# A change to a kernel

A Trainium2 kernel in raw Bass. Each change is traced through the code before it is run; then its result is given, and at the end why.

## The inputs

From the reference program:

~~~python
kernel_name = 'mk_seq_preln_d1_jaxref_r4_775e1c'
~~~

The reference program's inputs, by name, type and shape:

~~~text
L0_attn_x: float32 [16, 512, 256]
L0_attn_alpha: float32 []
L0_attn_Wq: float32 [256, 256]
L0_attn_bq: float32 [256]
L0_attn_Wk: float32 [256, 256]
L0_attn_bk: float32 [256]
L0_attn_Wv: float32 [256, 256]
L0_attn_bv: float32 [256]
L0_attn_W_o: float32 [16, 16, 16]
L0_attn_Wfc: float32 [256, 256]
L0_attn_bfc: float32 [256]
L0_ffn_W1: float32 [8, 256, 512]
L0_ffn_b1: float32 [8, 512]
L0_ffn_W3: float32 [8, 256, 512]
L0_ffn_b3: float32 [8, 512]
L0_ffn_W2: float32 [8, 512, 256]
L0_ffn_b2: float32 [8, 256]
L0_ffn_Wg: float32 [256, 8]
L0_ffn_bg: float32 [8]
L0_ffn_Wf: float32 [256, 256]
L0_ffn_bf: float32 [256]
~~~

## The kernel

This version passes the check below. Parts that the changes do not touch are left out, as marked.

~~~python
import numpy as np
import concourse.bass as bass
from concourse import mybir
from contextlib import ExitStack
F32 = mybir.dt.float32
F16 = mybir.dt.float16
BF16 = mybir.dt.bfloat16
I32 = mybir.dt.int32
U32 = mybir.dt.uint32
U16 = mybir.dt.uint16
ALU = mybir.AluOpType
ACT = mybir.ActivationFunctionType
AX = mybir.AxisListType
P = 128
B, S, D, H, HD = 16, 512, 256, 16, 16
MAX_W, MIN_W = 120, 24
HALF_MAX = MAX_W // 2
NT = S // P
NC = D // P
PAIRS = H // 2
Q = 64
NK = S // Q
ROUNDS = 2 * NK
# ... lines 24 to 27 left out
NE, HID, TOPK = 8, 512, 2
# ... lines 29 to 33 left out
META = 8
M_TOKEN, M_GATES, M_FIRST = 0, 2, 6
ROW = 2 * D + META
# ... lines 37 to 47 left out
N_MATS, MAT = 3, NC * HID
# ... lines 49 to 52 left out
def exists(b):
    return 0 <= b < B
def wait(eng, sem, value):
    if value <= 0:
        return
    eng.wait_ge(sem, value)
def wait_on_tick(nc, pool, tick, column, sem, value):
    if isinstance(value, int) and value <= 0:
        return
    pool.wait_ge(sem, value)
    nc.gpsimd.tensor_tensor(tick[:, column:column + 1], tick[:, NB:NB + 1], tick[:, NB:NB + 1], ALU.add)
LEAD_BATCHES = 2
FIRST_STEP, LAST_STEP = -1, B + 2
JOB_SLOTS = {0: ("V", 1, 0), 1: ("V", 1, 1), 2: ("T", 3, 0), 3: ("T", 3, 1), 4: ("D", -1, 0), 5: ("D", -1, 1), 6: ("QK", 3, 0),
             7: ("R", -2, 0), 9: ("QK", 3, 1), 10: ("G", -1, 0), 11: ("G", -1, 1), 12: ("QK", 3, 2), 13: ("M", 1, 0),
             14: ("G", -1, 2), 15: ("QK", 3, 3)}
def shared_bank_jobs():
# ... lines 70 to 73 left out
    for i in range(FIRST_STEP, LAST_STEP + 1):
        for n in sorted(JOB_SLOTS):
            stage, ahead, k = JOB_SLOTS[n]
# ... lines 77 to 97 left out
def loaded_expert(i):
    return (i + 1) // 2 if i % 2 and 0 <= (i + 1) // 2 < NE else None
def split_expert(i):
    return i // 2 if i % 2 == 0 and 0 <= i // 2 < NE else None
def stored_expert(i):
    return (i - 1) // 2 if i % 2 and 0 <= (i - 1) // 2 < NE else None
# ... lines 104 to 107 left out
def build_setup(nc, io, keep):
    with ExitStack() as ctx:
        def sb(name, shape, dt=F32):
            return ctx.enter_context(nc.sbuf_tensor(name, shape, dt))
        def sem(name):
            return ctx.enter_context(nc.semaphore(name))
# ... lines 114 to 142 left out
        s_w2 = [sem(f"s_w2in{p}") for p in range(2)]
        s_w2f = [sem(f"s_w2fst{p}") for p in range(2)]
        s_b2c = sem("s_b2c")
        s_b2, s_b2a, s_b2p, s_id, s_wt, s_wtc, s_wf, s_wfc, s_wcc, s_bias = (
            sem(n) for n in ("s_b2", "s_b2a", "s_b2p", "s_id", "s_wt", "s_wtc", "s_wfp", "s_wfc", "s_wcc", "s_bias"))
        s_ld, s_wo, s_wz, s_mag, s_all, s_iota, s_exp, s_exped, s_wc, s_flu = (
            sem(n) for n in ("s_ld", "s_wo", "s_wz", "s_mag", "s_all", "s_iota", "s_exp", "s_exped", "s_wc", "s_flu"))
# ... lines 150 to 152 left out
        def _(sp):
# ... lines 154 to 163 left out
            for n, dst in (("bfc", keep["bfc_row"]), ("bf", keep["bf_row"])):
                sp.dma_start(dst[:], io[n].rearrange("(a n) -> a n", a=1).to_broadcast([P, D])).then_inc(s_ld, 16)
            sp.dma_start(keep["bg_row"][:], io["bg"].rearrange("(a n) -> a n", a=1).to_broadcast([P, 8])).then_inc(s_ld, 16)
            sp.dma_start(keep["wg"][:], io["Wg"].rearrange("(c p) n -> p c n", p=P)).then_inc(s_ld, 16)
            sp.dma_start(last2[:], io["x"][:, S - 2:S, :]).then_inc(s_ld, 16)
            sp.dma_start(alpha[:], io["alpha"].to_broadcast([P, 1])).then_inc(s_ld, 16)
            for k in range(2):
                sp.dma_start(first2[:, k:k + 1], io["x"][0:1, S - 2 + k, 0:1].to_broadcast([P, 1])).then_inc(s_ld, 16)
# ... lines 172 to 174 left out
            for h in range(H):
                p0, e, half, seg = HD * (h % PAIRS), h % 2, h // 2 % 2, h // 4 % 2
# ... lines 177 to 182 left out
        def _(pool):
# ... lines 184 to 207 left out
            nc.gpsimd.partition_all_reduce(fluct_all[:], fluct[:], P, bass.bass_isa.ReduceOp.add).then_inc(s_all, 1)
        @block.scalar
        def _(act):
# ... lines 211 to 217 left out
            def copy_transposed(e):
                act.wait_ge(s_wt, e + 1)
                nc.scalar.activation(w2_t[e % 2][:], p_w2t[:, e % 2], ACT.Copy).then_inc(s_wtc, 1)
# ... lines 221 to 223 left out
            for e in range(NE):
# ... lines 225 to 229 left out
                nc.scalar.activation(w2f[e % 2][:], p_w2f[:, e % 2], ACT.Copy).then_inc(s_wfc, 1)
# ... lines 231 to 279 left out
        def _(dve):
# ... lines 281 to 287 left out
            nc.vector.memset(keep["fill_rows"][:, :, 2 * D:2 * D + 2].bitcast(I32), NOWHERE)
            dve.wait_ge(s_b2, 48)
            nc.vector.tensor_copy(b2_all[:], b2_t[:, :, :, None].to_broadcast([P, NC, NE, P])).then_inc(s_b2a, 1)
            for p in range(2):
                nc.vector.memset(keep["v"][p][:], 1.0)
            nc.vector.memset(keep["ks"][0][:], M_SCALE)
            dve.wait_ge(s_ld, LOADS)
            dve.drain()
            for k, n in enumerate(("q", "k", "v")):
                nc.vector.tensor_reduce(out=mag[:, k:k + 1], in_=w_in[n][:], axis=AX.XY, op=ALU.max, apply_absolute_value=True)
            for k in range(2):
                last = nc.vector.tensor_reduce(out=mag[:, M_BQ + k:M_BQ + k + 1], in_=b_cols[:, NC * k:NC * k + NC],
                                               axis=AX.X, op=ALU.max, apply_absolute_value=True)
            for k in range(2):
                last = nc.vector.tensor_reduce(out=mag[:, M_EB + NE * k:M_EB + NE * k + NE], in_=keep["b13"][:, k], axis=AX.X, op=ALU.max,
# ... lines 303 to 306 left out
            nc.vector.tensor_tensor(last2[:, 0, :], last2[:, 1, :], last2[:, 0, :], ALU.subtract)
            nc.vector.tensor_copy(sg[:, 0:1], alpha[:])
            nc.vector.tensor_tensor(first2[:, 0:1], first2[:, 1:2], first2[:, 0:1], ALU.subtract)
            dve.drain()
            nc.vector.tensor_reduce(out=fluct[0:B, :], in_=last2[:, 0, :], axis=AX.X, op=ALU.add,
                                    apply_absolute_value=True).then_inc(s_flu, 1)
            nc.vector.tensor_reduce(out=first2[:, 1:2], in_=first2[:, 0:1], axis=AX.X, op=ALU.max,
# ... lines 314 to 317 left out
            nc.vector.tensor_scalar(dist[Q:P, :], dist[Q:P, :], float(Q), None, ALU.add)
            nc.vector.tensor_copy(bv_wide[:], bv_cols[:, :, None].to_broadcast([P, NC, P]))
# ... lines 320 to 325 left out
            nc.vector.tensor_scalar(sg[:, 2:3], sg[:, 1:2], 1.0, None, ALU.add)
# ... lines 327 to 329 left out
            nc.vector.tensor_scalar(sg[:, 3:4], fluct_all[:], 1.0 / (B * D), None, ALU.mult)
            dve.drain()
            nc.vector.tensor_tensor(sg[:, 3:4], sg[:, 3:4], first2[:, 1:2], ALU.subtract)
            dve.drain()
            nc.vector.scalar_tensor_tensor(sg[:, 4:5], sg[:, 3:4], sg[:, 2:3], first2[:, 1:2], ALU.mult, ALU.add).then_inc(s_exp, 1)
# ... lines 335 to 337 left out
            for k in range(2):
                nc.vector.scalar_tensor_tensor(mag_all[:, M_BQ + k:M_BQ + k + 1], mag_all[:, M_WQ + k:M_WQ + k + 1], float(D),
                                               mag_all[:, M_BQ + k:M_BQ + k + 1], ALU.mult, ALU.add)
# ... lines 341 to 357 left out
            nc.vector.scalar_tensor_tensor(keep["unscale"][:, 3:4], mag_pow[:, M_BQ:M_BQ + 1], 1.0 / float(np.sqrt(HD)),
                                           mag_pow[:, M_BK:M_BK + 1], ALU.mult, ALU.mult)
            for k, n in enumerate(("q", "k", "v")):
                nc.vector.tensor_scalar(keep[f"w{n}_hi"][:], w_in[n][:], mag_inv[:, k:k + 1], None, ALU.mult)
            dve.drain()
            for k, n in enumerate(("q", "k", "v")):
                nc.vector.scalar_tensor_tensor(keep[f"w{n}_lo"][:], w_in[n][:], mag_inv[:, k:k + 1], keep[f"w{n}_hi"][:],
                                               ALU.mult, ALU.subtract)
            dve.wait_ge(s_exped, 2)
            nc.vector.tensor_scalar(sg[:, 6:7], sg[:, 5:6], 1.0, None, ALU.add)
# ... lines 368 to 370 left out
            nc.vector.tensor_scalar(sg[:, 7:8], sg[:, 6:7], float(MAX_W - MIN_W), float(MIN_W), ALU.mult, ALU.add)
# ... lines 372 to 376 left out
            nc.vector.tensor_tensor(keep["bfc_row"][:], p_w2t[:, 1, 1, 0:D], keep["bfc_row"][:], ALU.add)
            dve.drain()
def build_attention(nc, io, keep):
    with ExitStack() as ctx:
        def sb(name, shape, dt=F32):
            return ctx.enter_context(nc.sbuf_tensor(name, shape, dt))
        def pb(name, shape, dt=F32):
            return ctx.enter_context(nc.psum_tensor(name, shape, dt))
        def sem(name):
            return ctx.enter_context(nc.semaphore(name))
        xt = [sb(f"xt{p}", [P, NT, D]) for p in range(2)]
        xn = sb("xn", [P, NT, D])
# ... lines 389 to 395 stand in the diff
        qk_hi = sb("qk_hi", [P, 4, S], F16)
        qk_lo = sb("qk_lo", [P, 4, S], F16)
        probs = [sb(f"probs{p}", [P, 4, WIN]) for p in range(3)]
        out_t = sb("out_t", [P, 2, S])
        att_t = sb("att_t", [P, S])
# ... lines 401 to 403 left out
        m_rows = sb("m_rows", [Q, P], F16)
# ... lines 405 to 409 left out
        mv2 = sb("mv2", [P, NT, 2])
        rs2, var2 = sb("rs2", [P, NT]), sb("var2", [P, NT])
        lg, ge, gates = sb("lg", [P, NT, NE]), sb("ge", [P, NT, NE]), sb("gates", [P, NT, NE])
        gm, gs = sb("gm", [P, NT]), sb("gs", [P, NT])
        gw = [sb(f"gw{j}", [P, NT]) for j in range(TOPK)]
# ... lines 415 to 421 stand in the diff
        unscale = keep["unscale"]
        cnt_i, cnt_f = sb("cnt_i", [P, NE], I32), sb("cnt_f", [P, NE])
        first_f, fill_f = sb("first_f", [P, NE + 1]), sb("fill_f", [P, NE])
        mags, w_pow = sb("mags", [P, NE, N_MATS]), sb("w_pow", [P, NE, N_MATS])
        bound = sb("bound", [P, 2, NE])
        s_tab, s_mags, s_fill = sem("s_tab"), sem("s_mags"), sem("s_fill_first")
        w_mat = sb("w_mat", [P, N_MATS, MAT])
        w_hi, w_lo = sb("w_hi", [P, N_MATS, MAT], F16), sb("w_lo", [P, N_MATS, MAT], F16)
        w_sum = sb("w_sum", [P, N_MATS])
        w_mag, w_all, w_inv = sb("w_mag", [P, N_MATS]), sb("w_all", [P, N_MATS]), sb("w_inv", [P, N_MATS])
        w_rows = sb("w_rows", [P, P, N_MATS])
        s_magw, s_magr, s_wsum = sem("s_magw"), sem("s_magr"), sem("s_wsum")
        s_wld, s_wmag, s_wall, s_winv, s_whi, s_wlo, s_wst = (
            sem(n) for n in ("s_wld", "s_wmag", "s_wall", "s_winv", "s_whi", "s_wlo", "s_wst"))
# ... lines 436 to 438 left out
        p_sh = pb("p_sh", [P, 2, 512])
        mag_dram = nc.dram_tensor("mag_dram", [NE, P, N_MATS], F32, kind="Internal").ap()
        qk_dram = nc.dram_tensor("qk_dram", [2, 2, 2, D, S], F16, kind="Internal").ap()
        s_x = [sem(f"s_x{p}") for p in range(2)]
        s_xres = sem("s_xres")
        s_stage = [sem(f"s_stage{w}") for w in range(2)]
        s_stack = [[sem(f"s_stack{gk}{p}") for p in range(2)] for gk in range(2)]
        s_mrow = sem("s_mrow")
        s_x2st, s_scat = sem("s_x2st"), sem("s_scat")
        s_lg, s_ge, s_ch, s_xo = sem("s_lg"), sem("s_ge"), sem("s_ch"), sem("s_xo")
        s_mv1, s_rs1, s_xn = sem("s_mv1"), sem("s_rs1"), sem("s_xn")
        s_mv2, s_rs2, s_x2n = sem("s_mv2"), sem("s_rs2"), sem("s_x2n")
        s_full = [sem(f"s_full{p}") for p in range(2)]
        s_free = [sem(f"s_free{p}") for p in range(2)]
        s_xh, s_qk = sem("s_xh"), sem("s_qk")
        s_sc, s_mx = sem("s_sc"), sem("s_mx")
        s_st, s_pr, s_pv = sem("s_st"), sem("s_pr"), sem("s_pv")
        s_placed = sem("s_placed")
        s_att, s_res, s_hi2, s_lo2 = sem("s_att"), sem("s_res"), sem("s_hi2"), sem("s_lo2")
        s_taken = sem("s_taken")
        block = ctx.enter_context(nc.Block())
        STACK_DMAS = 12
        MROW_DMAS = 4
        HALF = PAIRS // 2
# ... lines 463 to 468 stand in the diff
            def load_residual(b):
                taken(sp, s_free, "D", b - 1, 1)
                sp.dma_start(x_res[:], io["x"][b].rearrange("(t p) d -> p t d", p=P)).then_inc(s_xres, 16)
            def stage(b, w):
# ... lines 473 to 493 stand in the diff
                    p0 = Q * e + 3 * HD
                    for half in range(2):
                        sp.dma_start(qs[b % 2][p0:p0 + 1, HALF * half:HALF * half + HALF, :].rearrange("a g (k q) -> a (g k) q", q=Q),
                                     m_rows[Q // 2 * e:Q // 2 * e + Q // 2, Q * half:Q * half + Q]).then_inc(s_mrow, 16)
            def store(b):
                sp.wait_ge(s_xo, b + 1)
                sp.dma_start(io["out"][b].rearrange("(t p) d -> p t d", p=P), x2[:]).then_inc(s_x2st, 16)
            load_x(0)
            load_x(1)
            for b in range(LEAD_BATCHES):
                stage(b, 0)
# ... lines 505 to 530 stand in the diff
                        sp.dma_start(keep["w_first"][part][:], io["w_split"][0, part].rearrange("p (k c) -> p k c", k=N_MATS)).then_inc(s_mags, 16)
                    sp.dma_start(mags[:], io["w_mags"].rearrange("e p k -> p e k")).then_inc(s_mags, 16)
            sp.wait_ge(s_tab, 1)
            fill(nc, sp, io, keep, 0, s_fill)
            sp.wait_ge(s_x2st, 16 * B)
            sp.wait_ge(s_fill, 16)
        @block.gpsimd
        def _(pool):
            def rstd(var, rs):
                return nc.gpsimd.tensor_tensor(rs[:], var[:], keep["neg_half"][:], ALU.pow)
            def norm(b):
                pool.wait_ge(s_mv1, b + 1)
                wait(pool, s_xn, b)
                rstd(var1, rs1)
                pool.drain()
                nc.gpsimd.tensor_tensor(shift1[:], less1[:], rs1[:], ALU.mult).then_inc(s_rs1, 1)
            def split_qk(b, k):
                taken(pool, s_free, "QK", b, k)
# ... lines 549 to 555 stand in the diff
                nc.gpsimd.tensor_copy(words[:, :, M_TOKEN:M_TOKEN + 2].bitcast(I32)[:, :, 0], keep["token"][:])
                nc.gpsimd.tensor_copy(gate_words[:, :, 0], gw[0][:])
                nc.gpsimd.tensor_copy(gate_words[:, :, 1], gw[1][:])
                nc.gpsimd.tensor_copy(words[:, :, M_FIRST:M_FIRST + 2].bitcast(F32)[:, :, 0], first[0][:])
                pool.drain()
                for t in range(1, NT):
                    nc.gpsimd.tensor_tensor(runs[:, t + 1, :], runs[:, t, :], ranks[:, 1, t, :], ALU.add)
                    pool.drain()
                nc.gpsimd.tensor_tensor(pos[:], ranks[:, 0], runs[:, 0:NT, :], ALU.add)
                pool.drain()
                nc.gpsimd.tensor_copy(runs[:, 0, :], runs[:, NT, :])
                nc.gpsimd.tensor_tensor(pos[:], pos[:], keep["region_row"][:, None, :].to_broadcast([P, NT, NE]), ALU.add)
                nc.gpsimd.tensor_scalar(keep["token"][:], keep["token"][:], float(S), 0.0, ALU.add, ALU.add)
                pool.drain()
                for j in range(TOPK):
                    nc.gpsimd.tensor_tensor(pick2[:], one[j][:], pos[:], ALU.mult)
                    pool.drain()
                    for half in (4, 2):
                        nc.gpsimd.tensor_tensor(pick2[:, :, 0:half], pick2[:, :, 0:half], pick2[:, :, half:2 * half], ALU.add)
# ... lines 575 to 596 stand in the diff
            def second_norm(b):
                pool.wait_ge(s_mv2, b + 1)
# ... lines 599 to 605 stand in the diff
                    split_qk(b, k)
            norm(2)
            for i in STEPS:
                if exists(i + 2) and i > FIRST_STEP:
# ... lines 610 to 623 stand in the diff
                    second_norm(i - 1)
                if exists(i - 2):
                    place(i - 2)
                if exists(i):
# ... lines 628 to 639 stand in the diff
            def norm(b):
                act.wait_ge(s_rs1, b + 1)
                filled(act, s_full, "T", b - 1, 1)
                for t in range(NT):
                    last = nc.scalar.activation(xn[:, t, :], xt[b % 2][:, t, :], ACT.Identity, bias=shift1[:, t:t + 1], scale=rs1[:, t:t + 1])
                last.then_inc(s_xn, 1)
            def transposed_hi(b, c):
# ... lines 647 to 650 left out
                nc.scalar.activation(xh[b % 2][:, c, :], p_sh[:, bank, :], ACT.Copy).then_inc(s_xh, 1)
            def scaled_qk(b, k):
                bank, _, full = job("QK", b, k)
                wait(act, s_qk, 4 * b + k - 3)
                wait(act, s_stage[k // 2], 32 * b)
# ... lines 656 to 660 left out
            def scaled_values(b, k):
                if k == 0:
                    wait(act, s_pv, ROUNDS * (b - 2))
                bank, _, full = job("V", b, k)
                act.wait_ge(s_full[bank], full)
                nc.scalar.activation(v[b % 3][:, 4 * k:4 * k + 4, :, 0:HD].rearrange("p j u d -> p (j u) d"),
                                     p_sh[:, bank, :].rearrange("p (n d) -> p n d", d=HD), ACT.Copy, scale=unscale[:, 2:3]).then_inc(s_free[bank], 1)
            def exps(b, n):
                r = ROUNDS * b + n
                lo, hi, _ = window(n % NK)
                act.wait_ge(s_st, r + 1)
                wait(act, s_pv, r - 2)
# ... lines 673 to 675 left out
            def maxima(b):
                bank, _, full = job("M", b, 0)
                act.wait_ge(s_full[bank], full)
                wait(act, s_mrow, 16 * MROW_DMAS * b)
                nc.scalar.activation(m_rows[:], p_sh[0:Q, bank, 0:P], ACT.Copy, scale=-1.0 / M_SCALE).then_inc(s_free[bank], 1)
            def gate_operand(b, c):
                bank, _, full = job("G", b, c)
                act.wait_ge(s_full[bank], full)
# ... lines 684 to 691 stand in the diff
                if k < 2:
                    act.dma_start(w_mat[:, k, :].rearrange("p (c h) -> p c h", c=NC),
                                  io[("W1", "W3")[k]][e].rearrange("(c p) h -> p c h", p=P)).then_inc(s_wld, 16)
                else:
                    act.dma_start(w_mat[:, k, :], io["w2f"][e]).then_inc(s_wld, 16)
            def spread_magnitudes(e, k):
# ... lines 698 to 700 left out
                else:
                    act.wait_ge(s_magw, 16 * e + 16)
                    wait(act, s_wsum, e)
                    act.dma_start(w_rows[:], mag_dram[e].rearrange("(a q) k -> a q k", a=1).to_broadcast([P, P, N_MATS])).then_inc(s_magr, 16)
            def squares(e, k):
                if k == 0:
                    act.wait_ge(s_wld, 48 * e + 48)
                    wait(act, s_wst, 48 * e)
                nc.scalar.activation(w_hi[:, k, :], w_mat[:, k, :], ACT.Square, accum_out=w_mag[:, k:k + 1]).then_inc(s_wmag, 1)
            def scaled_weights(e, k):
# ... lines 711 to 713 left out
                nc.scalar.activation(w_mat[:, k, :], w_mat[:, k, :], ACT.Copy, scale=w_inv[:, k:k + 1])
                act.drain()
                nc.scalar.activation(w_hi[:, k, :], w_mat[:, k, :], ACT.Copy).then_inc(s_whi, 1)
            def copy_ranks(b):
                bank, _, full = job("R", b, 0)
                act.wait_ge(s_full[bank], full)
                wait(act, s_placed, b)
                nc.scalar.activation(ranks[:].rearrange("p a t e -> p (a t e)"), p_sh[:, bank, 0:2 * NT * NE], ACT.Copy).then_inc(s_free[bank], 1)
# ... lines 722 to 724 left out
            for b in range(LEAD_BATCHES):
                norm(b)
# ... lines 727 to 730 left out
            for i in STEPS:
                for n in range(ROUNDS):
                    if exists(i):
                        exps(i, n)
                    if exists(i + 3) and n == 0:
                        norm(i + 3)
                    if exists(i + 1):
# ... lines 738 to 741 left out
                    if exists(i + 3):
# ... lines 743 to 746 left out
                    if exists(i - 2):
                        if n == 1:
                            gate_exp(i - 2)
                        if n == 7:
                            copy_ranks(i - 2)
                    if exists(i - 1):
                        if n in (10, 11):
                            gate_operand(i - 1, n - 10)
# ... lines 755 to 763 stand in the diff
                        if n in (0, 2):
                            spread_magnitudes(split_expert(i), n // 2)
                        if n in (10, 13, 14):
                            scaled_weights(split_expert(i), (10, 13, 14).index(n))
        @block.vector
        def _(dve):
            def over_experts(x):
                return x[:, :, None].to_broadcast([P, NT, NE])
# ... lines 772 to 774 left out
            def stats(st, mv, var, s_mv):
# ... lines 776 to 779 left out
                nc.vector.tensor_scalar(var[:], mv[:, :, 1], EPS, X_SCALE ** -2, ALU.add, ALU.mult).then_inc(s_mv, 1)
            def normalise(dst, x, mv, rs):
                for t in range(NT):
                    last = nc.vector.tensor_scalar(dst[:, t, :], x[:, t, :], mv[:, t, 0:1], rs[:, t:t + 1], ALU.subtract, ALU.mult)
                return last
            def first_stats(b):
# ... lines 786 to 789 left out
                wait(dve, s_rs1, b)
                nc.vector.tensor_scalar(less1[:], mv1[:, :, 0], -1.0, None, ALU.mult)
                nc.vector.tensor_scalar(var1[:], mv1[:, :, 1], EPS, X_SCALE ** -2, ALU.add, ALU.mult).then_inc(s_mv1, 1)
# ... lines 793 to 795 left out
            def transposed_lo(b, c):
                bank, _, _ = job("T", b, c)
                dve.wait_ge(s_xh, 2 * b + c + 1)
                nc.vector.tensor_tensor(xl[b % 2][:, c, :], p_sh[:, bank, :], xh[b % 2][:, c, :],
                                        ALU.subtract).then_inc(s_free[bank], 1)
            def magnitudes(e):
                dve.wait_ge(s_magr, 16 * e + 16)
                nc.vector.tensor_reduce(out=w_sum[:], in_=w_rows[:].rearrange("p q k -> p k q"), axis=AX.X, op=ALU.max).then_inc(s_wsum, 1)
            def weight_scales(e):
                dve.wait_ge(s_wall, e + 1)
                nc.vector.tensor_scalar(w_inv[:], w_all[:], W_TINY, None, ALU.max)
# ... lines 807 to 812 left out
            def row_max(r):
                b, gk, k = r // ROUNDS, r % ROUNDS // NK, r % NK
                lo, hi, _ = window(k)
                if r % ROUNDS == 0:
                    filled(dve, s_full, "M", b - 2, 0)
                dve.wait_ge(s_sc, r + 1)
                maxes = mx[:, b % 2, 0:Q].rearrange("p (e s k) -> p e s k", e=2, k=NK)[:, :, 2 * gk:2 * gk + 2, k]
                nc.vector.tensor_reduce(out=maxes, in_=p_max[:, :, 0:2 * WIN].rearrange("p e (s w) -> p e s w", s=2)[:, :, :, 0:hi - lo],
                                        axis=AX.X, op=ALU.max).then_inc(s_mx, 1)
            def take_out(b, gk):
                if gk == 0:
                    filled(dve, s_full, "D", b - 1, 1)
                dve.wait_ge(s_pv, ROUNDS * b + NK * gk + NK)
                for half in range(2):
                    nc.vector.transpose(out_t[:, half, :], p_out[:, half, :]).then_inc(s_taken, 1)
            def divide(b, gk):
                dve.drain()
                blocks = out_t[:].rearrange("p h (c r) -> p h c r", r=32)
                nc.vector.reciprocal(sums[:], blocks[:, :, :, HD])
                dve.drain()
                nc.vector.tensor_tensor(att_t[:].rearrange("p (c h d) -> p h c d", h=2, d=HD), blocks[:, :, :, 0:HD],
                                        sums[:, :, :, None].to_broadcast([P, 2, S // 32, HD]), ALU.mult)
                dve.drain()
                nc.vector.transpose(att[:, gk, :], att_t[:]).then_inc(s_att, 1)
            def residual(b, k):
                if k == 0:
                    dve.wait_ge(s_res, b + 1)
                    wait(dve, s_x2st, 16 * b)
                bank, _, full = job("D", b, k)
                dve.wait_ge(s_full[bank], full)
                nc.vector.tensor_tensor(x2[:, 2 * k:2 * k + 2, :], p_sh[:, bank, :].rearrange("p (t d) -> p t d", t=2),
                                        x_res[:, 2 * k:2 * k + 2, :], ALU.add).then_inc(s_free[bank], 1)
            def second_norm(b):
                dve.wait_ge(s_rs2, b + 1)
# ... lines 847 to 852 stand in the diff
                nc.vector.scalar_tensor_tensor(lg[:], p_sh[:, bank, 0:NT * NE].rearrange("p (t e) -> p t e", t=NT), 1.0 / X_SCALE,
                                               keep["bg_row"][:, None, :].to_broadcast([P, NT, NE]), ALU.mult, ALU.add).then_inc(s_free[bank], 1)
                dve.drain()
                nc.vector.tensor_reduce(out=gm[:], in_=lg[:], axis=AX.X, op=ALU.max)
                dve.drain()
                nc.vector.tensor_tensor(lg[:], lg[:], over_experts(gm), ALU.subtract).then_inc(s_lg, 1)
            def softmax_gates(b):
                dve.wait_ge(s_ge, b + 1)
                nc.vector.tensor_reduce(out=gs[:], in_=ge[:], axis=AX.X, op=ALU.add)
# ... lines 862 to 865 left out
            def choose(b, j):
                dve.drain()
                if j == 0:
                    wait(dve, s_placed, b)
                nc.vector.tensor_reduce(out=gw[j][:], in_=gates[:], axis=AX.X, op=ALU.max)
# ... lines 871 to 873 left out
                nc.vector.tensor_tensor(pick[:], one[j][:], keep["expert_row"][:, None, :].to_broadcast([P, NT, NE]), ALU.mult)
                dve.drain()
                nc.vector.tensor_reduce(out=first[j][:], in_=pick[:], axis=AX.X, op=ALU.max)
# ... lines 877 to 879 left out
                if j == 0:
                    nc.vector.scalar_tensor_tensor(gates[:], one[0][:], -2.0, gates[:], ALU.mult, ALU.add)
                else:
                    nc.vector.tensor_tensor(chosen[:], one[0][:], one[1][:], ALU.add).then_inc(s_ch, 1)
            def expert_tables():
                dve.wait_ge(s_placed, B)
                table = keep["table"]
                counts = keep["runs"][:, 0, :]
                nc.vector.tensor_scalar(cnt_i[:], counts, float(FT - 1), None, ALU.add)
                nc.vector.memset(first_f[:], 0.0)
                nc.vector.scalar_tensor_tensor(fill_f[:], keep["expert_row"][:], float(REGION), counts, ALU.mult, ALU.add)
                dve.drain()
                nc.vector.tensor_scalar(cnt_i[:], cnt_i[:], FT.bit_length() - 1, None, ALU.logical_shift_right)
                nc.vector.tensor_scalar(table[:, T_FILL, :], fill_f[:], -float(REGION), None, ALU.add)
# ... lines 894 to 897 left out
                for e in range(NE):
                    nc.vector.tensor_tensor(first_f[:, e + 1:e + 2], first_f[:, e:e + 1], cnt_f[:, e:e + 1], ALU.add)
                    dve.drain()
                nc.vector.tensor_copy(table[:, T_FIRST, :], first_f[:, 0:NE]).then_inc(s_tab, 1)
            def expert_scales():
# ... lines 903 to 906 left out
                for k in range(2):
                    nc.vector.scalar_tensor_tensor(bound[:, k, :], mags[:, :, k], BOUND, keep["b_mag"][:, k, :], ALU.mult, ALU.add)
# ... lines 909 to 928 left out
            for i in STEPS:
                for n in range(ROUNDS):
                    r = max_round(i, n)
                    if r is not None:
                        row_max(r)
                    if exists(i + 3):
                        if n in (3, 4):
                            transposed_lo(i + 3, n - 3)
                    if exists(i - 2):
# ... lines 938 to 941 left out
                    if exists(i - 1):
# ... lines 943 to 948 left out
                        if n == 7:
                            dve.drain()
                            part_stats(x2, st2, range(NT))
                            stats(st2, mv2, var2, s_mv2)
                    if exists(i):
                        if n == 9:
                            take_out(i, 0)
                        if n == 10:
                            divide(i, 0)
# ... lines 958 to 963 stand in the diff
                        if n == 5:
                            magnitudes(split_expert(i))
                        if n == 8:
                            weight_scales(split_expert(i))
                    if exists(i + 4):
# ... lines 969 to 976 left out
        def _(pe):
            def shared(stage, b, k):
                bank, free, _ = job(stage, b, k)
                wait(pe, s_free[bank], free)
                return bank
            def transposes(stage, b, c, src, ready):
                bank = shared(stage, b, c)
                if c == 0:
                    pe.wait_ge(ready, b + 1)
                for t in range(NT):
                    last = nc.tensor.transpose(p_sh[:, bank, P * t:P * t + P], src[:, t, P * c:P * c + P], keep["ident"][:])
                last.then_inc(s_full[bank], 1)
            def project(b, k):
# ... lines 990 to 995 left out
                for j, (w, x) in enumerate(terms):
# ... lines 997 to 1000 left out
            def values(b, k):
                terms = [(xh, keep["wv_hi"]), (xh, keep["wv_lo"]), (xl, keep["wv_hi"])]
                bank = shared("V", b, k)
                for j in range(4):
                    q0 = Q * (4 * k + j)
                    for term, (x, w) in enumerate(terms):
                        for c in range(NC):
                            for half in range(2):
                                last = nc.tensor.matmul(p_sh[Q * half:Q * half + Q, bank, P * j:P * j + P], x[b % 2][:, c, q0:q0 + Q],
                                                        w[:, c, P * half:P * half + P], start=(term == 0 and c == 0),
                                                        stop=(term == 2 and c == NC - 1), tile_position=(0, Q * half), skip_group_check=True)
                last.then_inc(s_full[bank], 1)
            def masked_scores(scores, n, left, right, depth):
                gk, k = n // NK, n % NK
                lo, hi, off = window(k)
                for e in range(2):
                    for half in range(2):
                        out = scores[Q * half:Q * half + Q, e, 0:2 * WIN].rearrange("p (s w) -> p s w", s=2)[:, :, 0:hi - lo]
                        nc.tensor.matmul(out, keep["ident_bf"][Q * e:Q * e + Q, Q * e:Q * e + Q],
                                         keep["mask"][Q * e:Q * e + Q, None, off:off + hi - lo].to_broadcast([Q, 2, hi - lo]), start=True,
                                         stop=False, tile_position=(Q * e, Q * half), skip_group_check=True)
                for s in range(2):
                    for e in range(2):
                        for half in range(2):
                            pr, rows_of = HALF * half + 2 * gk + s, slice(Q * e, Q * e + depth)
                            last = nc.tensor.matmul(scores[Q * half:Q * half + Q, e, WIN * s:WIN * s + hi - lo],
                                                    left[rows_of, pr, Q * k:Q * k + Q], right[rows_of, pr, lo:hi], start=False, stop=True,
                                                    tile_position=(Q * e, Q * half), skip_group_check=True)
                return last
            def score_for_max(r):
                b, n = r // ROUNDS, r % ROUNDS
                if n % NK == 0:
                    pe.wait_ge(s_stack[n // NK][b % 2], 16 * STACK_DMAS * (b // 2 + 1))
                wait(pe, s_mx, r)
                masked_scores(p_max, n, qs[b % 2], ks[b % 2], 3 * HD).then_inc(s_sc, 1)
            def score_for_exp(b, n):
                if n == 0:
                    pe.wait_ge(s_mrow, 16 * MROW_DMAS * (b + 1))
                wait(pe, s_pr, ROUNDS * b + n)
                masked_scores(p_exp, n, ks[b % 2], qs[b % 2], 3 * HD + 1).then_inc(s_st, 1)
            def weigh_values(r):
                b, gk, k = r // ROUNDS, r % ROUNDS // NK, r % NK
                lo, hi, _ = window(k)
                if r % ROUNDS == 0:
                    for j in range(2):
                        taken(pe, s_free, "V", b, j)
                if k == 0:
                    wait(pe, s_taken, 2 * (2 * b + gk))
                pe.wait_ge(s_pr, r + 1)
                for g in range(4):
                    for half in range(2):
                        rows_of = slice(Q * half, Q * half + Q)
                        last = nc.tensor.matmul(p_out[32 * g:32 * g + 32, half, lo:hi], v[b % 3][rows_of, k, 4 * gk + g, :],
                                                probs[r % 3][rows_of, g, 0:hi - lo], start=(k == 0), stop=(k == NK - 1),
                                                tile_position=(Q * half, 32 * g), skip_group_check=True)
                last.then_inc(s_pv, 1)
            def transpose_max(b):
                bank = shared("M", b, 0)
                pe.wait_ge(s_mx, ROUNDS * b + ROUNDS)
# ... lines 1060 to 1121 left out
    def sb(name, shape, dt=F32):
        return ctx.enter_context(nc.sbuf_tensor(name, shape, dt))
    keep = {"ident": sb("ident", [P, P]), "ident_h": sb("ident_h", [P, P], F16), "bf_row": sb("bf_row", [P, D]),
            "runs": sb("runs", [P, NT + 1, NE]), "expert_row": sb("expert_row", [P, NE]), "tick": sb("tick", [P, NB + 1])}
    return keep
def build_attention_kept(nc, ctx, keep):
    def sb(name, shape, dt=F32):
        return ctx.enter_context(nc.sbuf_tensor(name, shape, dt))
# ... lines 1130 to 1146 left out
    keep["qs"] = [sb(f"qs{p}", [P, PAIRS, S], F16) for p in range(2)]
    keep["ks"] = [sb(f"ks{p}", [P, PAIRS, S], F16) for p in range(2)]
    keep["v"] = [sb(f"v{p}", [P, NK, H // 2, 2 * HD]) for p in range(3)]
    keep["mx"] = sb("mx", [P, 2, P])
def build_experts(nc, io, kept):
    with ExitStack() as ctx:
        def sb(name, shape, dt=F32):
            return ctx.enter_context(nc.sbuf_tensor(name, shape, dt))
        def pb(name, shape, dt=F32):
            return ctx.enter_context(nc.psum_tensor(name, shape, dt))
        def sem(name):
            return ctx.enter_context(nc.semaphore(name))
# ... lines 1159 to 1174 left out
        s_w = [sem(f"s_w{e}") for e in range(NE)]
        s_fill, s_rows, s_t, s_tc, s_meta = sem("s_fill"), sem("s_rows"), sem("s_t"), sem("s_tc"), sem("s_meta")
        s_h, s_t1, s_t3, s_p, s_silu, s_hi, s_lo = (sem(n) for n in ("s_h13", "s_t1", "s_t3", "s_prod", "s_silu", "s_hhi", "s_hlo"))
        s_y, s_yb, s_yw, s_sc = sem("s_y"), sem("s_yb"), sem("s_yw"), sem("s_ysc")
        s_next = sem("s_next")
# ... lines 1180 to 1188 left out
        def _(sp):
            def weights(e):
                for part in range(2):
                    sp.dma_start(w[e][part][:], io["w_split"][e, part].rearrange("p (k c) -> p k c", k=N_MATS)).then_inc(s_w[e], 16)
# ... lines 1193 to 1259 left out
        def _(act):
            def copy_parts(g):
                act.wait_ge(s_t, g + 1)
                act.wait_ge(s_h, 4 * g)
                for c in range(NC):
                    nc.scalar.activation(xt[0][:, c, :], p_t[:, 0, c, :], ACT.Copy).then_inc(s_tc, 1)
            copy_parts(0)
            def body(e, j, g):
                for m in range(KC + 1):
# ... lines 1269 to 1273 left out
                    if m >= 1:
# ... lines 1275 to 1280 left out
                        nc.scalar.activation(h[0][:, k, :], hf[k % 2][:], ACT.Copy, scale=kept["h_scale"][:, e:e + 1]).then_inc(s_hi, 1)
                copy_parts(g + 1)
                act.wait_ge(s_sc, 64 * g)
                for b in range(NB):
                    if b % 2 == 0:
                        act.wait_ge(s_yb, 2 * g + b // 2 + 1)
                    nc.scalar.activation(yw[:, b, :], y[:, b, :], ACT.Copy, scale=gate[:, b:b + 1]).then_inc(s_yw, 1)
            tiles(act, body)
        @block.vector
        def _(dve):
# ... lines 1291 to 1295 left out
            def next_words():
                dve.drain()
                nc.vector.tensor_copy(meta_next[:], tile_rows[:, :, 2 * D:ROW]).then_inc(s_next, 1)
# ... lines 1299 to 1310 left out
            def split(e, g, k):
                dve.wait_ge(s_hi, 4 * g + (k + 1))
                nc.vector.scalar_tensor_tensor(h[1][:, k, :], hf[k % 2][:], kept["h_scale"][:, e:e + 1], h[0][:, k, :],
                                               ALU.mult, ALU.subtract).then_inc(s_lo, 1)
            def body(e, j, g):
                for m in range(KC):
                    dve.wait_ge(s_h, 4 * g + (m + 1))
                    dve.wait_ge(s_silu, 4 * g + max(m - 1, 0))
                    nc.vector.tensor_scalar(t3[m % 2][:], p_h[:, m % 2, 1, :], kept["undo13"][:, 1, e:e + 1], kept["b13"][:, 1, e, m:m + 1],
                                            ALU.mult, ALU.add).then_inc(s_t3, 1)
# ... lines 1321 to 1331 left out
                for k in range(2):
                    nc.vector.scalar_tensor_tensor(y[:, 2 * k:2 * k + 2, :], p_y[:, k], kept["undo2"][:, e:e + 1],
                                                   kept["b2_rows"][:, e, None, :].to_broadcast([P, 2, D]), ALU.mult, ALU.add).then_inc(s_yb, 1)
            tiles(dve, body)
        @block.gpsimd
        def _(pool):
            def body(e, j, g):
                pool.drain()
                pool.wait_ge(s_meta, g + 1)
                for b in range(NB):
                    wait_on_tick(nc, pool, kept["tick"], b, s_yw, 4 * g + (b + 1))
                    nc.gpsimd.indirect_dma_start(out=io["out"].rearrange("b s d -> (b s) d"), out_offset=bass.IndirectOffsetOnAxis(
                        ap=meta[:, b, M_TOKEN:M_TOKEN + 2].bitcast(I32), axis=0), in_=yw[:, b, :], in_offset=None,
                        bounds_check=TOKENS - 1, oob_is_err=False, compute_op=ALU.add).then_inc(s_sc, 16)
# ... lines 1346 to 1350 left out
    def sb(name, shape, dt=F32):
        return ctx.enter_context(nc.sbuf_tensor(name, shape, dt))
# ... lines 1353 to 1361 left out
def build_program(nc, io):
    io = dict(io)
    io["routed"] = nc.dram_tensor("routed", [NE * REGION, ROW], U16, kind="Internal").ap()
    io["w2f"] = nc.dram_tensor("w2f_scratch", [NE, P, MAT], F32, kind="Internal").ap()
    io["w_split"] = nc.dram_tensor("w_split", [NE, 2, P, N_MATS * MAT], F16, kind="Internal").ap()
    io["w_mags"] = nc.dram_tensor("w_mags", [NE, P, N_MATS], F32, kind="Internal").ap()
# ... lines 1368 to 1379 left out
def kernel(**inputs):
# ... lines 1381 to 1385 left out
    arrays, io = {}, {}
    for name, given in _INS.items():
# ... lines 1388 to 1399 left out
        io[name] = nc.dram_tensor(f"in_{name}", a.shape, _mybir.dt.from_np(a.dtype), kind="ExternalInput").ap()
    io["out"] = nc.dram_tensor("out_0", [B, S, D], _mybir.dt.float32, kind="ExternalOutput").ap()
# ... lines 1402 to 1404 left out
~~~

## The check

Each version is built for the chip and then run in the instruction-level simulator with its race detector on. The run must end, and the outputs must be finite and agree with the reference within bounds. A version can fail by a data race, a semaphore race, a deadlock, NaN or inf, wrong values, a read of memory that it has not written, or a refusal by the build. The simulator fills memory that was never written with NaN and refuses most reads of bytes that still belong to an earlier tile.

## Change 1, to the kernel above

~~~diff
--- before.py
+++ after.py
@@ -389,7 +389,7 @@
         x_res = sb("x_res", [P, NT, D])
         x2 = sb("x2_sb", [P, NT, D])
         x2n = sb("x2n", [P, NT, D])
-        rows = [sb(f"rows{p}", [P, NT, ROW], F16) for p in range(2)]
+        rows = [sb(f"rows{p}", [P, NT, ROW], F16) for p in range(3)]
         xh = [sb(f"xh{p}", [P, NC, S], F16) for p in range(2)]
         xl = [sb(f"xl{p}", [P, NC, S], F16) for p in range(2)]
         qf = sb("qf", [P, 4, S])
@@ -415,7 +415,7 @@
         one = [sb(f"one{j}", [P, NT, NE]) for j in range(TOPK)]
         pick, pick2, pos = sb("pick", [P, NT, NE]), sb("pick2", [P, NT, NE]), sb("pos", [P, NT, NE])
         chosen = sb("chosen", [P, NT, NE], BF16)
-        slots = [sb(f"slots{p}", [P, TOPK, NT], I32) for p in range(2)]
+        slots = [sb(f"slots{p}", [P, TOPK, NT], I32) for p in range(3)]
         slot = sb("slot", [P, NT])
         ranks, first = sb("ranks", [P, 2, NT, NE]), [sb(f"first{j}", [P, NT]) for j in range(TOPK)]
         qs, ks, v, mx = keep["qs"], keep["ks"], keep["v"], keep["mx"]
@@ -463,6 +463,9 @@
         STEPS = range(FIRST_STEP, LAST_STEP + 1)
         @block.sync
         def _(sp):
+            def after_round(i, n):
+                if exists(i):
+                    sp.wait_ge(s_st, ROUNDS * i + n + 1)
             def load_x(b):
                 wait(sp, s_xn, b - 1)
                 sp.dma_start(xt[b % 2][:], io["x"][b].rearrange("(t p) d -> p t d", p=P)).then_inc(s_x[b % 2], 16)
@@ -473,21 +476,23 @@
                 sp.wait_ge(s_qk, 4 * b + 2 * w + 2)
                 for part, src in enumerate((qk_hi, qk_lo)):
                     sp.dma_start(qk_dram[b % 2, part, w].rearrange("(m p) s -> p m s", p=P), src[:, 2 * w:2 * w + 2, :]).then_inc(s_stage[w], 16)
-            def stack(b, gk):
+            def stack(b, gk, w):
+                dst = (qs, ks)[w][b % 2]
                 wait(sp, s_st, ROUNDS * (b - 2) + NK * gk + NK)
-                for w, (dst, parts) in enumerate(((qs, (0, 1, 0)), (ks, (0, 0, 1)))):
-                    sp.wait_ge(s_stage[w], 32 * (b + 1))
-                    for e in range(2):
-                        for term, part in enumerate(parts):
-                            p0 = Q * e + HD * term
-                            src = qk_dram[b % 2, part, w].rearrange("(g e d h s) t -> g e d h (s t)", g=2, e=2, d=HD, h=2)[gk, e]
-                            sp.dma_start(dst[b % 2][p0:p0 + HD, :, :].rearrange("p (h g s) t -> p g h (s t)", h=2, g=2)[:, gk],
-                                         src).then_inc(s_stack[gk][b % 2], 16)
-            def store_weights(e):
+                sp.wait_ge(s_stage[w], 32 * (b + 1))
+                for e in range(2):
+                    for term, part in enumerate(((0, 1, 0), (0, 0, 1))[w]):
+                        p0 = Q * e + HD * term
+                        src = qk_dram[b % 2, part, w].rearrange("(g e d h s) t -> g e d h (s t)", g=2, e=2, d=HD, h=2)[gk, e]
+                        sp.dma_start(dst[p0:p0 + HD, :, :].rearrange("p (h g s) t -> p g h (s t)", h=2, g=2)[:, gk],
+                                     src).then_inc(s_stack[gk][b % 2], 16)
+            def store_high_weights(e):
+                sp.wait_ge(s_whi, 3 * e + 3)
+                sp.dma_start(io["w_split"][e, 0], w_hi[:].rearrange("p k c -> p (k c)")).then_inc(s_wst, 16)
+                sp.dma_start(io["w_mags"][e], w_all[:]).then_inc(s_wst, 16)
+            def store_low_weights(e):
                 sp.wait_ge(s_wlo, 3 * e + 3)
-                for part, src in enumerate((w_hi, w_lo)):
-                    sp.dma_start(io["w_split"][e, part], src[:].rearrange("p k c -> p (k c)")).then_inc(s_wst, 16)
-                sp.dma_start(io["w_mags"][e], w_all[:]).then_inc(s_wst, 16)
+                sp.dma_start(io["w_split"][e, 1], w_lo[:].rearrange("p k c -> p (k c)")).then_inc(s_wst, 16)
             def store_max(b):
                 taken(sp, s_free, "M", b, 0)
                 for e in range(2):
@@ -505,26 +510,34 @@
                 load_x(b + 2)
                 stage(b, 1)
                 for gk in range(2):
-                    stack(b, gk)
+                    for w in range(2):
+                        stack(b, gk, w)
             for i in STEPS:
-                if exists(i + 4) and i > FIRST_STEP:
-                    load_x(i + 4)
+                if 2 <= i + 1 < B:
+                    stack(i + 1, 1, 0)
+                    after_round(i, 1)
+                    stack(i + 1, 1, 1)
+                if stored_expert(i) is not None:
+                    store_high_weights(stored_expert(i))
                 if exists(i + 2) and i > FIRST_STEP:
+                    after_round(i, 2)
                     stage(i + 2, 1)
+                if exists(i + 5):
+                    after_round(i, 4)
+                    load_x(i + 5)
                 if exists(i):
                     load_residual(i)
                 if stored_expert(i) is not None:
-                    store_weights(stored_expert(i))
+                    store_low_weights(stored_expert(i))
                 if exists(i + 2) and i > FIRST_STEP:
-                    stack(i + 2, 0)
+                    for w in range(2):
+                        stack(i + 2, 0, w)
+                if exists(i + 3):
+                    stage(i + 3, 0)
                 if exists(i + 1):
                     store_max(i + 1)
-                if exists(i + 3):
-                    stage(i + 3, 0)
                 if exists(i - 1):
                     store(i - 1)
-                if exists(i + 2) and i > FIRST_STEP:
-                    stack(i + 2, 1)
                 if i == B - 1:
                     sp.wait_ge(s_wst, 48 * NE)
                     for part in range(2):
@@ -549,7 +562,7 @@
                 nc.gpsimd.tensor_tensor(qk_lo[:, k, :], qf[:, k, :], qk_hi[:, k, :], ALU.subtract).then_inc(s_qk, 1)
             def place(b):
                 runs = keep["runs"]
-                words = rows[b % 2][:, :, 2 * D:ROW]
+                words = rows[b % 3][:, :, 2 * D:ROW]
                 gate_words = words[:, :, M_GATES:M_GATES + 4].bitcast(F32)
                 taken(pool, s_free, "R", b, 0)
                 nc.gpsimd.tensor_tensor(runs[:, 1, :], runs[:, 0, :], ranks[:, 1, 0, :], ALU.add)
@@ -575,22 +588,19 @@
                         pool.drain()
                     nc.gpsimd.tensor_tensor(slot[:], pick2[:, :, 0], pick2[:, :, 1], ALU.add)
                     pool.drain()
-                    last = nc.gpsimd.tensor_copy(slots[b % 2][:, j, :], slot[:])
+                    last = nc.gpsimd.tensor_copy(slots[b % 3][:, j, :], slot[:])
                 last.then_inc(s_placed, 1)
                 pool.drain()
             def scatter(b, j):
                 for t in range(NT):
                     nc.gpsimd.indirect_dma_start(out=io["routed"], out_offset=bass.IndirectOffsetOnAxis(
-                        ap=slots[b % 2][:, j, t:t + 1], axis=0), in_=rows[b % 2][:, t, :].bitcast(U16), in_offset=None).then_inc(s_scat, 16)
+                        ap=slots[b % 3][:, j, t:t + 1], axis=0), in_=rows[b % 3][:, t, :].bitcast(U16), in_offset=None).then_inc(s_scat, 16)
             def all_magnitudes(e):
                 pool.wait_ge(s_wsum, e + 1)
                 nc.gpsimd.tensor_tensor(w_all[:], w_sum[:], keep["half"][:], ALU.pow).then_inc(s_wall, 1)
             def low_weights(e, k):
                 pool.wait_ge(s_whi, 3 * e + k + 1)
                 nc.gpsimd.tensor_tensor(w_lo[:, k, :], w_mat[:, k, :], w_hi[:, k, :], ALU.subtract).then_inc(s_wlo, 1)
-            def residual_out(b):
-                pool.wait_ge(s_x2n, b + 1)
-                nc.gpsimd.tensor_tensor(x2[:], x2[:], keep["bf_row"][:, None, :].to_broadcast([P, NT, D]), ALU.add).then_inc(s_xo, 1)
             def residual_bias(b):
                 pool.wait_ge(s_xres, 16 * b + 16)
                 nc.gpsimd.tensor_tensor(x_res[:], x_res[:], keep["bfc_row"][:, None, :].to_broadcast([P, NT, D]), ALU.add).then_inc(s_res, 1)
@@ -599,7 +609,7 @@
                 rstd(var2, rs2).then_inc(s_rs2, 1)
             def low_rows(b):
                 pool.wait_ge(s_hi2, b + 1)
-                nc.gpsimd.tensor_tensor(rows[b % 2][:, :, D:2 * D], x2n[:], rows[b % 2][:, :, 0:D], ALU.subtract).then_inc(s_lo2, 1)
+                nc.gpsimd.tensor_tensor(rows[b % 3][:, :, D:2 * D], x2n[:], rows[b % 3][:, :, 0:D], ALU.subtract).then_inc(s_lo2, 1)
             for b in range(LEAD_BATCHES):
                 norm(b)
                 for k in range(4):
@@ -610,14 +620,12 @@
                     split_qk(i + 2, 3)
                 if exists(i - 2):
                     low_rows(i - 2)
-                if exists(i - 3):
-                    scatter(i - 3, 0)
-                    scatter(i - 3, 1)
                 if split_expert(i) is not None:
                     all_magnitudes(split_expert(i))
                 if stored_expert(i) is not None:
-                    for k in range(N_MATS):
-                        low_weights(stored_expert(i), k)
+                    low_weights(stored_expert(i), 2)
+                if exists(i - 3):
+                    scatter(i - 3, 0)
                 if exists(i + 3):
                     split_qk(i + 3, 0)
                 if exists(i - 1):
@@ -628,12 +636,15 @@
                     residual_bias(i)
                 if exists(i + 3):
                     split_qk(i + 3, 1)
-                if exists(i - 1):
-                    residual_out(i - 1)
+                if exists(i + 4):
+                    norm(i + 4)
                 if exists(i + 3):
                     split_qk(i + 3, 2)
-                if exists(i + 4):
-                    norm(i + 4)
+                if exists(i - 3):
+                    scatter(i - 3, 1)
+                if split_expert(i) is not None:
+                    low_weights(split_expert(i), 0)
+                    low_weights(split_expert(i), 1)
             pool.wait_ge(s_scat, 16 * TOPK * NT * B)
         @block.scalar
         def _(act):
@@ -684,8 +695,8 @@
                 nc.scalar.activation(xt2[:, c, :], p_sh[:, bank, :], ACT.Copy).then_inc(s_free[bank], 1)
             def high_rows(b):
                 act.wait_ge(s_x2n, b + 1)
-                wait(act, s_scat, 128 * (b - 1))
-                nc.scalar.activation(rows[b % 2][:, :, 0:D], x2n[:], ACT.Copy).then_inc(s_hi2, 1)
+                wait(act, s_scat, 128 * (b - 2))
+                nc.scalar.activation(rows[b % 3][:, :, 0:D], x2n[:], ACT.Copy).then_inc(s_hi2, 1)
             def load_weights(e, k):
                 if k == 0:
                     wait(act, s_wlo, 3 * e)
@@ -755,9 +766,8 @@
                         if n == 11:
                             high_rows(i - 1)
                     if loaded_expert(i) is not None:
-                        if n == 9:
-                            for k in range(N_MATS):
-                                load_weights(loaded_expert(i), k)
+                        if n in (8, 9, 10):
+                            load_weights(loaded_expert(i), n - 8)
                         if n in (13, 14, 15):
                             squares(loaded_expert(i), n - 13)
                     if split_expert(i) is not None:
@@ -847,6 +857,8 @@
                 filled(dve, s_full, "G", b - 1, 1)
                 wait(dve, s_lo2, b)
                 normalise(x2n, x2, mv2, rs2).then_inc(s_x2n, 1)
+            def residual_out(b):
+                nc.vector.tensor_tensor(x2[:], x2[:], keep["bf_row"][:, None, :].to_broadcast([P, NT, D]), ALU.add).then_inc(s_xo, 1)
             def logits(b):
                 bank, _, full = job("G", b, 2)
                 dve.wait_ge(s_full[bank], full)
@@ -958,6 +970,8 @@
                     if exists(i - 1):
                         if n == 9:
                             second_norm(i - 1)
+                        if n == 11:
+                            residual_out(i - 1)
                         if n == 15:
                             logits(i - 1)
                     if split_expert(i) is not None:
~~~

### Trace

1. Hunks in order.
- `rows` and `slots` go from 2 to 3 buffers.
- `after_round(i, n)` is added on sync: a wait on `s_st`.
- `stack` is split per `w`. `store_weights` becomes a high part (32 on `s_wst`) and a low part (16).
- The sync loop is reordered: `stack(i+1,1,·)` opens the step, `load_x(i+5)` replaces `load_x(i+4)`, and `stage(i+3,0)` precedes `store_max`.
- `place`, `scatter` and `low_rows` index `b % 3`. `residual_out` leaves gpsimd.
- The gpsimd loop changes: scatter halves are separated, `norm(i+4)` moves earlier, and `low_weights` is divided between two steps.
- `high_rows` waits `s_scat` for `128 * (b - 2)` instead of `128 * (b - 1)`.
- `load_weights` is spread over n = 8, 9, 10.
- `residual_out` is placed on vector at n = 11.

2. Growth in SBUF. A `rows` buffer is 4 × 520 × 2 = 4160 bytes per partition and a `slots` buffer is 32 bytes. The whole total cannot be formed from the printed lines, and the growth is small.

3. Does `residual_out` on vector keep its order? `normalise(x2n, x2, ...)` at n = 9 reads `x2`, and the in-place add at n = 11 follows on the same in-order engine, with `divide(i, 0)` and its drains at n = 10 between. `x2` came from `residual`, before the drain at n = 7. `store(b)` waits `s_xo` for b+1, and `residual(b+1)` waits `s_x2st` for 16(b+1). `bf_row` was loaded in setup, where vector waits `s_ld`. The add takes two SBUF inputs from partition 0. Closed.

4. Are the weight splits still counted correctly? For e = 0, gpsimd runs `low_weights(0,0)` and `(0,1)` at the end of step 0 and `(0,2)` in step 1. ACT produces `s_whi` at n = 10, 13, 14 of step 0. In step 1, `load_weights(1,0)` waits `s_wlo` for 3, which gpsimd supplies early in that step. For e = 7 the steps are 14 and 15, inside the range. `s_wst` gets 32 + 16 = 48 per expert, matching `48 * e` in `squares` and `48 * NE`. `w_lo` is rewritten by e+1 only after `s_whi` from `scaled_weights(e+1)`, which ACT issues after `squares(e+1,0)` waited 48(e+1). `w_all` follows the same chain through `s_wmag`. Closed.

5. Are loads of x safe? At i = -1, `load_x(4)` waits `s_xn` ≥ 3, given by ACT `norm(2)` at step -1, n = 0. In general `load_x(i+5)` needs `s_xn` ≥ i+4, given by `norm(i+3)` at n = 0. The last is `load_x(15)` at i = 10. `s_x` is split by parity and `s_xn` implies that the older load was consumed. Closed.

6. Do the split stacks cover every batch and count? Preface: 0 and 1. Loop: `stack(2,0,·)` in step 0 and `stack(2,1,·)` in step 1, up to `stack(15,1,·)` in step 14. Each gk gets 6 + 6 = 12 DMAs, as `STACK_DMAS` says. `stack(i+1,1,0)` waits `s_stage[0]` ≥ 32(i+2) while `stage(i+2,0)` may be in flight, but sync already met that value in `stack(i+1,0,0)` before issuing that stage. The destination wait `ROUNDS*(b-2)+16` equals 16·i for b = i+1. Closed.

7. Does `stage(i+3,0)` before `store_max(i+1)` overwrite `qk_dram` that `stack(i+1,1,0)` is reading? The stage waits `s_qk` ≥ 4(i+3)+2, thus project k = 1 at slot 9. M(i+1) in slot 13 needs all 16 maxima; with one `row_max` per n, round 15 falls by n = 13 and round 8 by n = 6. The PE waits the whole gk = 1 stack at round 8, so if the PE follows that schedule the reads precede slot 9. The PE loop and `max_round` are left out, so this is likely rather than certain. For `after_round(i,1)`, a deadlock would need round 8 placed by n = 1; the printed lines do not show that.

8. Can earlier `norm(i+4)` on gpsimd hang? It holds `split_qk(i+3,2)` until `s_mv1`. `scaled_qk(b,k)` waits only `s_qk` ≥ 4b+k-3, at most 4b, so ACT and PE do not need that split within the step. No cycle appears.

9. Does `s_scat` still prove that the third buffer is free? One batch gives 2 × 4 × 16 = 128. `high_rows(b)` runs in step b+1, n = 11, and waits 128(b-2), intended to mean batches 0 to b-3. For b = 3 it waits 128 in step 4.
- Step 3 on gpsimd: `scatter(0,0)`, later `scatter(0,1)`.
- Step 4 on gpsimd: `split_qk(6,3)`, `low_rows(2)`, `all_magnitudes(2)`, then `scatter(1,0)`, four more DMAs adding 16 each to the same `s_scat`.
So in step 4, before n = 11 on ACT, up to 192 may be headed for the semaphore while the wait asks for 128.

10. Does anything make gpsimd know batch 0 landed before it issues `scatter(1,0)`? `low_rows(2)` waits `s_hi2` ≥ 3, that is `high_rows(2)`, whose wait is 128 × 0 and is skipped. The only other `s_scat` wait on gpsimd is the final one. In a middle trip, b = 8: `high_rows(8)` in step 9 waits 768, while `scatter(6,0)` of step 9 may be in flight beside `scatter(5,1)` from step 8; `low_rows(7)` only proved 640. The last, b = 15 in step 16, waits 1664 with `scatter(13,0)` in flight.

11. Was the old wait free of this? It asked for 128(b-1), batches to b-2. The next scatter, of b-1, stood in step b+2 after `low_rows(b)`, which needs `s_hi2` from the very activation behind the wait. No later increment could exist then, so the new constant removes that protection.

12. Does queue order rescue it? The Trainium skill (DMA: Bandwidth & Descriptors) says that DMAs through one engine are not ordered in completion, that a DMA runs over up to 16 engines which finish independently, and that two in-flight DMAs sharing one semaphore can let a later one's early increments satisfy the earlier one's wait. Increments from `scatter(1,0)` can thus stand in for missing ones of `scatter(0,1)`, and ACT then writes `rows[0][:, :, 0:D]` while batch 0 may still be read.

13. Weighing: step 9 is in the program order on every schedule from b = 3 on, and is a wait that different increments can meet; the possible overwrite of `rows` is its consequence. Step 7 is a lesser doubt. The forecast is a semaphore race on `s_scat`.

Verdict before the run: it fails with a semaphore race (chance of passing: 12 in 100).

### Result

The version failed with a semaphore race.

~~~text
SemaphoreRace: Activation (I-3326) waits for semaphore $149 s_scat >= 128, which can be met by Pool (I-1580) (incremented it to 80), Pool (I-1583) (incremented it to 96), Pool (I-1586) (incremented it to 112), Pool (I-1589) (incremented it to 128) and also by Pool (I-1598) (incremented it to 144), Pool (I-1601) (incremented it to 160), Pool (I-1604) (incremented it to 176), Pool (I-1607) (incremented it to 192): on hardware the wait may pass after either.
~~~

## Trying a fix

Steps 9 to 12 found it: in `high_rows(3)` Activation's `s_scat >= 128` admits batch 0's increments up to 128 and `scatter(1, 0)`'s 144 to 192. The repair must separate neighbouring batches' counts; one semaphore per `rows` buffer does so and keeps the third buffer's slack.

~~~diff
--- before.py
+++ after.py
@@ -445,5 +445,5 @@
         s_stack = [[sem(f"s_stack{gk}{p}") for p in range(2)] for gk in range(2)]
         s_mrow = sem("s_mrow")
-        s_x2st, s_scat = sem("s_x2st"), sem("s_scat")
+        s_x2st, s_scat = sem("s_x2st"), [sem(f"s_scat{p}") for p in range(3)]
         s_lg, s_ge, s_ch, s_xo = sem("s_lg"), sem("s_ge"), sem("s_ch"), sem("s_xo")
         s_mv1, s_rs1, s_xn = sem("s_mv1"), sem("s_rs1"), sem("s_xn")
@@ -595,5 +595,5 @@
                 for t in range(NT):
                     nc.gpsimd.indirect_dma_start(out=io["routed"], out_offset=bass.IndirectOffsetOnAxis(
-                        ap=slots[b % 3][:, j, t:t + 1], axis=0), in_=rows[b % 3][:, t, :].bitcast(U16), in_offset=None).then_inc(s_scat, 16)
+                        ap=slots[b % 3][:, j, t:t + 1], axis=0), in_=rows[b % 3][:, t, :].bitcast(U16), in_offset=None).then_inc(s_scat[b % 3], 16)
             def all_magnitudes(e):
                 pool.wait_ge(s_wsum, e + 1)
@@ -646,5 +646,6 @@
                     low_weights(split_expert(i), 0)
                     low_weights(split_expert(i), 1)
-            pool.wait_ge(s_scat, 16 * TOPK * NT * B)
+            for p in range(3):
+                pool.wait_ge(s_scat[p], 16 * TOPK * NT * len(range(p, B, 3)))
         @block.scalar
         def _(act):
@@ -696,5 +697,5 @@
             def high_rows(b):
                 act.wait_ge(s_x2n, b + 1)
-                wait(act, s_scat, 128 * (b - 2))
+                wait(act, s_scat[b % 3], 128 * (b // 3))
                 nc.scalar.activation(rows[b % 3][:, :, 0:D], x2n[:], ACT.Copy).then_inc(s_hi2, 1)
             def load_weights(e, k):
~~~

`high_rows(b)` now counts only batches b-3, b-6 and so on. The next increments on that semaphore come from `scatter(b, ·)`, behind `low_rows(b)` and its `s_hi2` wait, so they follow this wait. The final counts are 768, 640 and 640. Two more semaphores and a left-out use of `s_scat` are small risks; the larger is the order of `stage(i + 3, 0)` against the gk = 1 stack, which rests on left-out lines. A pass is likelier than not. Chance of passing: 83 in 100.

The patched version failed with a data race.

~~~text
RaceCondition: Single-core race (core 0)
WRITE(x2_sb) without proper synchronization with prior op READ(x2_sb) which is DVE instruction #1234, but this WRITE is only synchronized with DVE instructions through #1233.
Prior Instruction I-6675 : DVE TensorScalarPtr wait:S[s_lo2]>=15 out=[dt.float32@x2n_set:[[1024, 128], [1, 256]]] in=[dt.float32@x2_sb_set:[[1024, 128], [1, 256]], dt.float32@mv2_set:[[8, 128], [1, 1]], dt.float32@rs2_set:[[4, 128], [1, 1]]] op0=AluOpType.subtract reverse0=False op1=AluOpType.mult reverse1=False apply_transpose=False is_tensor_scalar_addr=False is_scalar_tensor_tensor=False is_tensor_tensor_scan=False negate_second_output=False 
[cut]
~~~

### A second try, on top of the first

The first fault is gone: no `s_scat` wait is named, and a data race that it hid now shows. The message is cut before it identifies the writer. Its reader, DVE #1234 with `s_lo2` >= 15, is the first slice of `normalise` in `second_norm(15)`, step 16, n = 9. The likely writer is `residual_out(15)` at n = 11, the in-place add on `x2` that the change moved to vector. Up to i = 15 the drains of `divide(i, 0)` at n = 10 stand between; at i = 16 `exists(i)` is false, so no printed drain or wait does, and program order alone is not accepted. The repair must complete those reads before the add. A `dve.drain()` inside `residual_out` does so in every step and keeps the add on vector.

~~~diff
--- before.py
+++ after.py
@@ -860,4 +860,5 @@
                 normalise(x2n, x2, mv2, rs2).then_inc(s_x2n, 1)
             def residual_out(b):
+                dve.drain()
                 nc.vector.tensor_tensor(x2[:], x2[:], keep["bf_row"][:, None, :].to_broadcast([P, NT, D]), ALU.add).then_inc(s_xo, 1)
             def logits(b):
~~~

The drain finishes all four `normalise` reads of `x2` before the add writes, in step 16 as in the earlier ones. It waits for no other engine, so it adds no deadlock, and it changes no count or space. The run had reached batch 15, so most of the attention stage has been passed. What could remain is a fault in the last steps or in the experts stage, neither of which the patches alter otherwise. Chance of passing: 90 in 100.

The patched version passed the check.

The pass shows the check accepts both patches together. It was not run on a chip. The second run no longer stopped on `s_scat`, and the third accepts the added drain, which cures the race named there. Up to step 15 the new drain follows those of `divide`, so it is needed only in step 16. The cut message does not name the writer; that it is `residual_out(15)` is borne out by the pass, since the drain is the only new line. Nothing of the change is given up. A wait for `s_x2n` at `b + 1` in `residual_out` is another way, not run. The first try says that the repair must separate neighbouring batches' counts, which is too strict: a gpsimd wait on the one `s_scat` for `128 * (b - 2)` before `scatter(b - 2, 0)` would put the later increments after the counted ones (not run).

## Why change 1 failed

The deciding rule is on the Trainium skill's DMA page: when DMAs of several slots are in flight together and a wait is meant for the older slot alone, each slot needs its own semaphore, since a later one's engine completions can fill the count. An increment that the wait did not count is safe if it is ordered after the wait, or after the increments that the wait counted; here it is ordered after neither. Before the change, the next scatter stood behind the same activation as the wait. A chip can be harmed: ACT may overwrite `rows[0]` while batch 0 is still being read (not run).

The second fault has its own rule: the race detector does not take issue order on one engine as the end of an earlier compute read. Here the add of `residual_out`, which writes over bytes that `normalise` reads slice by slice, needs a drain or a wait between them in every step, the last ones included. Before the change, the add ran on gpsimd behind `pool.wait_ge(s_x2n, b + 1)`, which the last instruction of `normalise` meets. No run shows whether a chip would be harmed by this second fault.

The trace in hindsight. The forecast was right for the first fault. Steps 9 and 10 decided it, and step 11 correctly names the old protection. The forecast missed the second fault.

Step 3 is false for the last trip: "with `divide(i, 0)` and its drains at n = 10 between". At i = 16, `exists(i)` is false, so no `divide` runs. The second run failed there, and the patched version, with `dve.drain()` in `residual_out`, passed.

Step 8 is false: "waits only `s_qk`". `scaled_qk` also has `wait(act, s_stage[k // 2], 32 * b)`. Its conclusion stands: that wait needs only the staging of batches before b, and the patched version ran without a deadlock.

Step 7 rested on left-out lines and a guessed `row_max` schedule. The patched version keeps the lines in question and passed, so neither its deadlock nor its `qk_dram` doubt fails the check.

To carry over. When a buffer ring deepens and a wait on a shared DMA semaphore is relaxed by one batch, check whether the next batch's DMAs can be issued before that wait has passed; if so, their increments can meet it, unless they are ordered after the increments that it counts. When an operation moves to another engine, check in the first and last steps too that what separates it from earlier reads still runs.
